# A change to a kernel

A Trainium2 kernel in raw Bass. Each change is traced through the code before it is run; then its result is given, and at the end why.

## The inputs

From the reference program:

~~~python
kernel_name = 'mk_cond_resid_d2_seqx_r4_aac9f7'
~~~

The reference program's inputs, by name, type and shape:

~~~text
x: float32 [8, 512, 256]
cond_256: float32 [8, 64]
L0_cond_Wqkv: float32 [768, 256]
L0_cond_bqkv: float32 [768]
L0_cond_Wout: float32 [256, 256]
L0_cond_bout: float32 [256]
L0_cond_Wc1: float32 [256, 320]
L0_cond_bc1: float32 [256]
L0_cond_Wc2: float32 [16, 256]
L0_cond_bc2: float32 [16]
L0_cond_We1: float32 [256, 64]
L0_cond_be1: float32 [256]
L0_cond_We2: float32 [256, 256]
L0_cond_be2: float32 [256]
L0_cond_ln_g: float32 [256]
L0_cond_ln_b: float32 [256]
L1_cond_rms_w: float32 [256]
L1_cond_wg_W: float32 [256, 8]
L1_cond_wg_b: float32 [8]
L1_cond_gg_W: float32 [64, 8]
L1_cond_gg_b: float32 [8]
L1_cond_W1: float32 [8, 256, 512]
L1_cond_b1: float32 [8, 512]
L1_cond_W2: float32 [8, 512, 512]
L1_cond_b2: float32 [8, 512]
L1_cond_W3: float32 [8, 512, 256]
L1_cond_b3: float32 [8, 256]
~~~

## The kernel

This version passes the check below. Parts that the changes do not touch are left out, as marked.

~~~python
import math
from contextlib import ExitStack
import numpy as np
import concourse.bass as bass
from concourse import mybir
P = 128
B, S, E = 8, 512, 256
H, HD = 16, 16
CD = 64
NX, M = 8, 512
T = B * S
ET = E // P
TT = S // P
G = 4
NG = H // G
HW = 32
SUM = HD
# ... lines 18 to 29 left out
TS = 256
TILES_MAX = 2 * T // TS + NX - 1
CAP = T + TS
ROW = E + 16
VW = E + HD
CW, DEST = E, E + NX
# ... lines 36 to 40 left out
WSCALE = 16.0
MT = M // P
SUB = TS // P
SNAPSHOT = B - 3
EARLY = (2 * (SNAPSHOT + 1) * S - NX * (TS - 1)) // TS + 1
# ... lines 46 to 48 left out
F16 = mybir.dt.float16
# ... lines 50 to 86 left out
def program(nc, dram, out):
    with ExitStack() as ctx:
        def sb(name, shape, dt=F32):
            return ctx.enter_context(nc.sbuf_tensor(name, shape, dt))
        banks = [ctx.enter_context(nc.psum_tensor(f"bank{i}", [P, 512], F32)) for i in range(8)]
        xs = nc.dram_tensor("xs", [NX * CAP + TS, ROW], F32).ap()
        parts_dram = nc.dram_tensor("parts_dram", [2, 2 * E, S], F16).ap()
        model(nc, ctx, dram, sb, banks, xs, parts_dram, out)
# ... lines 95 to 101 left out
def after(engine, semaphore, count):
    if not (isinstance(count, int) and count == 0):
        engine.wait_ge(semaphore, count)
# ... lines 105 to 121 left out
    15: [("c1", 1, 1)],
}
SETUP_PLAN = {-27: ["cond"], -18: ["wog"], -17: ["fp"], 1: ["fpT"], 2: ["gg"], 3: ["field"], 5: ["fa"]}
# ... lines 125 to 130 stand in the diff
TAIL = {0: [("ot", 3)], 1: [("at", 1)], 2: [("op", 0), ("op", 1)], 3: [("op", 2), ("op", 3)], 7: [("count", 0)]}
TABLE_AT = {(FINAL - 2, 0): 0, (FINAL - 2, 1): 1, (FINAL - 1, 0): 2, (FINAL - 1, 1): 3,
            (FINAL, 0): 4, (FINAL, 1): 5, (FINAL + 1, 0): 6}
RANK_AT = {FINAL + 6 + 2 * n: (1 + n // 2, n % 2) for n in range(2 * AHEAD - 1)}
SPLIT_AT = {FINAL + 4 + n: (n // 4, n % 4) for n in range(4 * AHEAD)}
# ... lines 136 to 164 left out
def model(nc, ctx, dram, sb, banks, xs, parts_dram, out):
    def sem(name):
        return ctx.enter_context(nc.semaphore(name))
    arena = sb("arena", [P, NX, 2, WEIGHTS], F16)
# ... lines 169 to 177 stand in the diff
    y = sb("y", [P, 2, SUB, E])
    tag = sb("tile_tag", [P, 2, SUB, ROW - E])
    y_dest = sb("y_dest", [P, 2, SUB], I32)
# ... lines 181 to 192 left out
    high, low, at = {}, {}, 0
    for n in SPLIT:
        width = VW if n == "wv" else E
        high[n], low[n] = (carve(raw_words.bitcast(F16), at + c * ET * width, [P, ET, width]) for c in range(2))
        at += 2 * ET * width
    lg = carve(raw_words, at // 2, [B, S])
    owned = [carve(raw_words, at // 2 + S, [P, EARLY, NX]), carve(raw_words, 0, [P, TILES_MAX + 2, 2 * NX])]
    product_of = [carve(raw_words, at // 2 + S + EARLY * NX, [P, EARLY, NX]),
                  carve(raw_words, 2 * NX * (TILES_MAX + 2), [P, TILES_MAX + 2, 2 * NX])]
    early = hh[0][:, :, :, :].rearrange("p r m n -> p (r m n)").bitcast(F32)
# ... lines 203 to 209 stand in the diff
    b3_words = b3[:, :, :].rearrange("p x e -> p (x e)")
    oT, vsum, bvx = carve(b3_words, 0, [P, S]), carve(b3_words, S, [P, E]), carve(b3_words, S + E, [P, VW])
    shift = carve(b3_words[:, S + E + VW:S + E + VW + S].bitcast(F16), 0, [G, 2, S])
# ... lines 213 to 218 left out
    w = {n: carve(region_, at, SHAPES[n]) for region_, at, n in (
        (pr_words, 0, "wq"), (pr_words, ET * E, "wk"), (hl_words[1], 0, "pe"), (x_words, 0, "bo"))}
    w.update(wo=wox[:, :, 0:E], bv=bvx[:, 0:E], b3=b3)
    for name, words, at in (("small", small, 0), ("cond", hl_words[0], 0), ("norm", hh_words, 0),
                            ("coh", pr_words, 2 * ET * E), ("field", pr_words, 4 * ET * E)):
# ... lines 224 to 234 left out
    ident = sb("ident16", [P, P], F16)
    ones16, tri16 = sb("ones16", [P, P], F16), sb("tri16", [P, P], F16)
    mx = sb("mx", [P, 2, TT, G])
# ... lines 238 to 244 stand in the diff
    squared_rows = sb("squared", [P, TT, E], BF16)
    squared = [squared_rows[:, t, :] for t in range(TT)]
    ssq, ms, rstd, power = (sb(n, [P, TT]) for n in ("ssq", "ms", "rstd", "power"))
    best_logit, total, inverse, first_key, second_key = (
        sb(n, [P, TT]) for n in ("best_logit", "total", "inverse", "first_key", "second_key"))
    top = sb("top", [P, 2, TT])
    hot = sb("hot", [P, 2, TT, NX])
    logit, gate, left, key, row, part = (sb(n, [P, TT, NX]) for n in ("logit", "gate", "left", "key", "row", "part"))
    both = sb("both", [P, TT, NX], F16)
    picked = sb("picked", [P, 2, TT, NX])
    NO = TILES_MAX + 2
# ... lines 256 to 261 left out
    tables = [{n: sb(f"{n}{c}", [P, size], I32) for n in ("expert", "rank", "row")} for c, size in enumerate((EARLY, NO))]
    def entry(name, i):
        late = not isinstance(i, int) or i >= EARLY
        return tables[late][name][0:1, bass.ds(i, 1)]
    x_in, xr_in = sem("x_in"), sem("xr_in")
    first_in, second_in, third_in, fourth_in = (sem(n + "_in") for n in ("first", "second", "third", "fourth"))
    w_high, w_low, wg_set, wgr_set, boc_set = sem("w_high"), sem("w_low"), sem("wg_set"), sem("wgr_set"), sem("boc_set")
    cleared, ones_set, bank_cleared = sem("cleared"), sem("ones_set"), sem("bank_cleared")
    max_set, field_exp, field_set = sem("max_set"), sem("field_exp"), sem("field_set")
    fp_set = sem("fp_set")
    x_hi, x_lo = sem("x_hi"), sem("x_lo")
    parts_high, parts_done = sem("parts_high"), sem("parts_done")
    parts_out, stack_in = sem("parts_out"), sem("stack_in")
    lower_out, lower_in = sem("lower_out"), sem("lower_in")
    a_ready, a_read, b_ready, b_read = sem("a_ready"), sem("a_read"), sem("b_ready"), sem("b_read")
    mx_split, shift_in = sem("mx_split"), sem("shift_in")
    slots_free, out_copied = sem("slots_free"), sem("out_copied")
    misc_ready, misc_read = [sem("ready0"), sem("ready1")], [sem("read0"), sem("read1")]
    z_ready, ez_ready, coh_set = sem("z_ready"), sem("ez_ready"), sem("coh_set")
    fv_set, faded, xr_ready = sem("fv_set"), sem("faded"), sem("xr_ready")
    gates_kept = sem("gates_kept")
    squares, logit_link, logits_set, gate_exp = sem("squares"), sem("logit_link"), sem("logits_set"), sem("gate_exp")
    best_set, hot_set, row_link, picked_set = sem("best_set"), sem("hot_set"), sem("row_link"), sem("picked_set")
    v_set, vhalf_set, vpart_set = sem("v_set"), sem("vhalf_set"), sem("vpart_set")
    marked, placed, scattered = sem("marked"), sem("placed"), sem("scattered")
    slot_set = sem("slot_set")
# ... lines 288 to 294 stand in the diff
    lo = [sem(f"lo{i}") for i in range(2)]
    y_made, y_done, y_out = sem("y_made"), sem("y_done"), [sem("y_out0"), sem("y_out1")]
    tag_in = [sem(f"tag_in{i}") for i in range(2)]
    b3_in = sem("b3_in")
# ... lines 299 to 305 stand in the diff
        for i in range(UNROLLED):
            body(i, i % 2, i // 2 + 1)
        engine.wait_ge(late_set, 1)
        with engine.Fori(0, (TILES_MAX - UNROLLED) // 2) as pair:
# ... lines 310 to 315 left out
    def lows_before(rank, half):
        return 4 * (rank - 1) + 2 * half + 2
    def evicted(engine, t):
        side, no = USES[t]
        engine.wait_ge(misc_read[side], no + 1)
    @block.sync
    def _(sp):
        def load(names, done):
            for n in names:
                sp.dma_start(w[n][tuple(slice(None) for _ in w[n].shape)], dram[n]).then_inc(done, 16)
        def load_x(b):
            sp.dma_start(xT[:, :, :], dram["xT"][:, :, b * S:(b + 1) * S]).then_inc(x_in, 16)
        def write_parts(n, b):
            i, done = PROJECTIONS[n], lower_out if b == 0 and n < 2 else parts_out
            sp.wait_ge(parts_done, 4 * b + n + 1)
            after(sp, stack_in, READS * b)
# ... lines 332 to 335 left out
        def read_first_stacks():
            for upper, written, done in ((0, lower_out, lower_in), (1, parts_out, stack_in)):
                pairs = slice(upper * PAIRS // 2, (upper + 1) * PAIRS // 2)
# ... lines 339 to 341 left out
        def read_stacks(b, j):
# ... lines 343 to 345 left out
            read_stack(b, j, slice(0, PAIRS), stack_in)
        def read_stack(b, j, pairs, done):
            for half in range(2):
                r = slice(half * ROW_HALF + j * HD, half * ROW_HALF + (j + 1) * HD)
                for stack, c, first in ((q, Q_PARTS[j], 0), (k, K_PARTS[j], E)):
                    here = parts_dram[c][first:first + E, :].rearrange("(i two d) n -> two d i n", two=2, d=HD)
                    sp.dma_start(stack[r, b % 2, pairs, :], here[half][:, pairs, :]).then_inc(done, 16)
        def store_shift(g, b):
            evicted(sp, ("mt", g, b))
            for half in range(2):
                r = half * ROW_HALF + STACK
                sp.dma_start(q[r:r + 1, b % 2, 2 * g:2 * g + 2, :], shift[2 * half:2 * half + 2, g % 2, :])\
                    .then_inc(shift_in, 16)
        def keep_rows(b):
            evicted(sp, ("op", 3, b))
            sp.dma_start(out[b * S:(b + 1) * S, :].rearrange("(t p) e -> p t e", p=P), rows[:, :, 0:E])\
                .then_inc(rows_kept, 16)
        def load_rank(rank, half):
            if rank > 0:
                sp.wait_ge(split_lo, lows_before(rank, half))
# ... lines 366 to 374 stand in the diff
        def fill(end):
            sp.dma_start(xs[bass.ds(end, S + TS), :].rearrange("(p r) n -> p r n", r=PADS), dram["pads"])\
                .then_inc(filled, 16)
# ... lines 378 to 384 left out
        for s in range(FIRST, LAST):
# ... lines 386 to 402 left out
            if s == -1:
                sp.dma_start(xs[NX * CAP:NX * CAP + TS, :].rearrange("(p r) n -> p r n", r=TS // P),
                             dram["pads"][:, 0:TS // P, :]).then_inc(filled, 16)
            if s == FINAL + 2:
                sp.wait_ge(early_set, 1)
                evicted(sp, ("c1", 1, B - 1))
                load_rank(0, 0)
                load_rank(0, 1)
            if s in RANK_AT:
# ... lines 412 to 438 stand in the diff
                sp.wait_ge(v_set, TT * B)
                sp.wait_ge(shift_in, 32 * B * NG)
                sp.dma_start(b3[:, :, :], dram["b3"]).then_inc(b3_in, 16)
            if r is not None and r + 1 < NX:
# ... lines 443 to 445 left out
            if now is not None and 4 <= now < 8:
                sp.wait_ge(ends_set, 1)
                for e in range(2 * (i - 4), 2 * (i - 3)):
                    fill(sp.value_load(iend[0:1, e:e + 1], min_val=0, max_val=NX * CAP - S - TS))
            if now == UNROLLED - 1:
                sp.wait_ge(scattered, 16 * 2 * TT * B)
# ... lines 452 to 458 stand in the diff
    def _(pool):
        def split_x(b):
            pool.wait_ge(x_hi, b + 1)
            nc.gpsimd.tensor_tensor(x_low[:, b % 2, :, :], xT[:, :, :], x_high[:, b % 2, :, :], ALU.subtract)\
                .then_inc(x_lo, 1)
        def split_projection(i, b):
            evicted(pool, ("pj", i, b))
            after(pool, parts_out, written_before(b))
# ... lines 467 to 470 left out
            nc.gpsimd.tensor_tensor(parts[:, 1, i, :], full[:, i, :], parts[:, 0, i, :], ALU.subtract)\
                .then_inc(parts_done, 1)
        def fade(i, b):
            evicted(pool, ("ot", 2 * i + 1, b))
            c = slice(i * E // 2, (i + 1) * E // 2)
            pool.wait_ge(fv_set, b + 1)
            nc.gpsimd.tensor_tensor(att[:, :, c], att[:, :, c], fv[:, :, c], ALU.add).then_inc(faded, 1)
        def field_values(b):
            evicted(pool, ("vs", 0, b))
            evicted(pool, ("fa", 0, 0))
            after(pool, faded, 2 * b)
            nc.gpsimd.tensor_tensor(fv[:, :, :], vsum[:, None, :].to_broadcast([P, TT, E]),
                                    fa[:, :, b:b + 1].to_broadcast([P, TT, E]), ALU.mult).then_inc(fv_set, 1)
        def bias_values(i, b):
            evicted(pool, ("v", i, b))
# ... lines 486 to 490 left out
        def sum_values(b):
            pool.wait_ge(v_set, TT * (b + 1))
            evicted(pool, ("gg", 0, 0))
# ... lines 494 to 498 left out
        def scale_logits(b):
# ... lines 500 to 505 left out
            nc.gpsimd.tensor_tensor(logit[:, :, :], rows[:, :, E:E + NX], rstd[:, :, None].to_broadcast([P, TT, NX]),
                                    ALU.mult).then_inc(logit_link, 1)
            pool.wait_ge(logit_link, n + 3)
            evicted(pool, ("gg", 0, 0))
            nc.gpsimd.tensor_tensor(logit[:, :, :], logit[:, :, :], gbias[:, b:b + 1, :].to_broadcast([P, TT, NX]),
                                    ALU.add).then_inc(logits_set, 1)
        def lower_logits(b):
            pool.wait_ge(best_set, b + 1)
            nc.gpsimd.tensor_tensor(logit[:, :, :], logit[:, :, :], best_logit[:, :, None].to_broadcast([P, TT, NX]),
                                    ALU.subtract).then_inc(logits_set, 1)
        def mark(b):
            pool.wait_ge(hot_set, b + 1)
            nc.gpsimd.tensor_tensor(both[:, :, :], hot[:, 0, :, :], hot[:, 1, :, :], ALU.add).then_inc(marked, 1)
        def weigh_rows(b):
            n = 2 * b
            pool.wait_ge(marked, b + 1)
            nc.gpsimd.tensor_tensor(part[:, :, :], gate[:, :, :], inverse[:, :, None].to_broadcast([P, TT, NX]), ALU.mult)\
                .then_inc(row_link, 1)
# ... lines 524 to 532 stand in the diff
            pool.wait_ge(v_set, TT * (b + 1))
            nc.gpsimd.tensor_copy(xr[:, :, E:E + NX], v[:, b % 2, :, H, 0:NX]).then_inc(gates_kept, 1)
        def add_out_bias(i):
            nc.gpsimd.tensor_tensor(xr[:, i, 0:E], xr[:, i, 0:E], w["bo"][:, :], ALU.add).then_inc(xr_ready, 1)
        def targets(b):
            pool.wait_ge(placed, b + 1)
# ... lines 539 to 549 stand in the diff
                nc.gpsimd.tensor_tensor(hl[which][:, par, m, :], hf[which][:, m, :], hh[which][:, par, m, :],
                                        ALU.subtract).then_inc(lo[which], 1)
                if which == 1 and m == MT - 2 and not (isinstance(i, int) and i == 0):
                    pool.wait_ge(y_done, i)
                    after(pool, y_out[par], (nth - 1) * 16 * SUB)
        def scatter_result(par):
            for s in range(SUB):
                pool.indirect_dma_start(out=out, out_offset=bass.IndirectOffsetOnAxis(ap=y_dest[:, par, s:s + 1], axis=0),
# ... lines 558 to 564 stand in the diff
        nc.gpsimd.memset(bvx[:, E + NX:VW], 0.0).then_inc(cleared, 1)
        nc.gpsimd.memset(high["wv"][:, :, E + NX:VW], 0.0).then_inc(cleared, 1)
        nc.gpsimd.memset(low["wv"][:, :, E + NX:VW], 0.0).then_inc(cleared, 1)
        pool.wait_ge(second_in, 16 * len(SECOND_LOADS))
        nc.gpsimd.tensor_copy(ident[:, :], w["ident"][:, :]).then_inc(cleared, 1)
        nc.gpsimd.tensor_scalar(region[:, :], w["count"][:, 0:NX], float(CAP), None, ALU.mult).then_inc(cleared, 1)
        nc.gpsimd.tensor_copy(tri16[:, :], w["tri"][:, :]).then_inc(cleared, 1)
        for s in range(FIRST, LAST):
            b, at = s // SLOTS, s % SLOTS
            if at == 1 and 0 <= b < B:
                evicted(pool, ("coh", 0, b))
                nc.gpsimd.tensor_scalar(z[:, :, :], z[:, :, :], -88.0, None, ALU.max).then_inc(z_ready, 1)
            if at == 2:
                if 0 <= b - 1 < B:
                    fade(1, b - 1)
                if 0 <= b < B:
                    pool.wait_ge(ez_ready, b + 1)
                    nc.gpsimd.tensor_scalar(coh[:, b % 2, :, :], ez[:, :, :], 1e-8 / KEEP, (1.0 + 1e-8) / KEEP,
                                            ALU.mult, ALU.add).then_inc(coh_set, 1)
# ... lines 584 to 653 left out
        pool.wait_ge(y_done, TILES_MAX)
        pool.wait_ge(y_out[TILES_MAX % 2], 16 * SUB * (TILES_MAX // 2))
        scatter_result((TILES_MAX - 1) % 2)
        for par in range(2):
            pool.wait_ge(y_out[par], 16 * SUB * ((TILES_MAX + 1 - par) // 2))
        pool.wait_ge(scattered, 16 * 2 * TT * B)
    @block.tensor
    def _(pe):
# ... lines 662 to 683 left out
        def pv(s):
# ... lines 685 to 688 left out
            if s % SLOTS == 0:
                pe.wait_ge(cleared, 11)
                pe.wait_ge(bank_cleared, 1)
                pe.wait_ge(v_set, TT * (s // SLOTS + 1))
            for h in range(G):
                last = nc.tensor.matmul(pv_bank[HW * h:HW * h + SUM + 1, :], v[:, par, jt, g * G + h, :], pr[:, jt, h, :],
                                        start=(jt == 0), stop=(jt == TT - 1), tile_position=(0, HW * h))
            last.then_inc(slots_free, 1)
        def inputs_ready(t):
# ... lines 698 to 700 left out
            if what == "v":
                pe.wait_ge(wg_set, 2)
                pe.wait_ge(cleared, 11)
# ... lines 704 to 728 left out
            elif what == "mt":
                pe.wait_ge(mx_split, b * NG + i + 1)
                pe.wait_ge(cleared, 11)
# ... lines 732 to 740 left out
            elif what == "count":
                pe.wait_ge(marked, b + 1)
                pe.wait_ge(cleared, 12)
# ... lines 744 to 749 left out
        def turned(m, src):
            for t in range(TT):
                last = nc.tensor.transpose(m[:, t * P:(t + 1) * P], src(t), w["ident"][:, :])
            return last
        def product(t):
# ... lines 755 to 759 left out
            if what in ("pj", "c1"):
                n = "wc1x" if what == "c1" else "wq" if i < ET else "wk"
                f = slice(i % ET * P, (i % ET + 1) * P)
                for e in range(ET):
                    last = thirds(m[:, :], high[n][:, e, f], low[n][:, e, f], x_high[:, b % 2, e, :], x_low[:, b % 2, e, :],
                                  e == 0, e == ET - 1, False)
            elif what == "v":
                r = slice(i * P, (i + 1) * P)
                for e in range(ET):
                    last = thirds(m[:, 0:VW], high["wv"][:, e, :], low["wv"][:, e, :], x_high[:, b % 2, e, r],
                                  x_low[:, b % 2, e, r], e == 0, e == ET - 1, True)
            elif what == "cond":
                for f in range(ET):
                    nc.tensor.matmul(m[:, f * B:(f + 1) * B], w["we1"][:, f * P:(f + 1) * P], w["cT"][:, :],
                                     start=(f == 0), stop=True, skip_group_check=True)
                    last = nc.tensor.matmul(m[:, (ET + f) * B:(ET + f + 1) * B], w["wc1c"][:, f * P:(f + 1) * P],
                                            w["cT"][:, :], start=False, stop=True, skip_group_check=True)
            elif what == "wog":
# ... lines 778 to 781 left out
                for e in range(ET):
                    last = nc.tensor.matmul(m[:, ET * NX:(ET + 1) * NX], bocr[:, e, :], wgr[:, e, :],
                                            start=False, stop=(e == ET - 1), skip_group_check=True)
            elif what == "gg":
                for c in range(B):
                    last = nc.tensor.matmul(m[:, c * NX:(c + 1) * NX], crep[:, c, :], w["gg"][:, :],
                                            start=(c == 0), stop=True, skip_group_check=True)
            elif what == "fp":
                for e in range(ET):
                    last = nc.tensor.matmul(m[0:B, 0:E], e1[:, e, :], w["we2"][:, e, :], start=(e == 0), stop=(e == ET - 1))
            elif what == "fpT":
                for e in range(ET):
                    last = nc.tensor.transpose(m[:, e * B:(e + 1) * B], fp[:, e * P:(e + 1) * P], w["ident"][0:B, 0:B])
            elif what == "field":
                for e in range(ET):
                    last = nc.tensor.matmul(m[0:B, :], fpT[:, e, :], w["pe"][:, e, :], start=(e == 0), stop=(e == ET - 1))
            elif what == "fa":
                for t2 in range(TT):
                    last = nc.tensor.transpose(m[:, t2 * B:(t2 + 1) * B], lg[:, t2 * P:(t2 + 1) * P], w["ident"][0:B, 0:B])
            elif what == "coh":
                for t2 in range(TT):
                    for e in range(ET):
                        last = nc.tensor.matmul(m[:, t2 * H:(t2 + 1) * H], hT[:, e, t2 * P:(t2 + 1) * P],
                                                w["wc2"][:, e, :], start=(t2 == 0 and e == 0), stop=(e == ET - 1),
                                                skip_group_check=True)
            elif what == "vs":
                last = nc.tensor.matmul(m[:, 0:E], ones[:, :], vpart[:, :], start=True, stop=True)
            elif what == "mt":
                turned_shift = m[0:G, 0:S // 2].bitcast(F16)
                for t2 in range(TT):
                    last = nc.tensor.transpose(turned_shift[:, t2 * P:(t2 + 1) * P], mxp[:, i % 2, t2, :], ident[:, :])
            elif what == "ot":
                last = turned(m, lambda t2: oT[:, t2 * P:(t2 + 1) * P])
            elif what == "at":
                last = turned(m, lambda t2: att[:, t2, i * P:(i + 1) * P])
            elif what == "op":
                for e in range(ET):
                    last = nc.tensor.matmul(m[:, 0:E + NX], attT[:, e, i * P:(i + 1) * P], wox[:, e, :],
                                            start=(e == 0), stop=(e == ET - 1))
            elif what == "count":
                marks = both[:, :, :].rearrange("p t e -> p (t e)")
                nc.tensor.matmul(m[:, 0:TT * NX], tri16[:, :], marks, start=True, stop=True, skip_group_check=True)
                for t2 in range(1, TT + 1):
# ... lines 825 to 846 stand in the diff
                if m % 2 == 0 and not (isinstance(i, int) and i == 0):
                    pe.wait_ge(full_set[which], (i - 1) * MT + m + 2)
                out = layer[which][m // 2][:, m % 2 * TS:(m % 2 + 1) * TS]
                c = slice(m * P, (m + 1) * P)
                for k in range(K):
                    if which == 1 and m == 0:
                        pe.wait_ge(lo[0], i * MT + k + 1)
                    ah, al = (xh[:, k, :], xl[:, k, :]) if which == 0 else (hh[0][:, par, k, :], hl[0][:, par, k, :])
                    for n, (a, part) in enumerate(((ah, 0), (ah, 1), (al, 0))):
# ... lines 856 to 861 stand in the diff
            for s in range(SUB):
                r = slice(s * P, (s + 1) * P)
                for k in range(MT):
                    if s == 0:
                        pe.wait_ge(lo[1], i * MT + k + 1)
                    ah, al = hh[1][:, par, k, r], hl[1][:, par, k, r]
                    for n, (a, part) in enumerate(((ah, 0), (ah, 1), (al, 0))):
                        last = nc.tensor.matmul(y_bank[:, s * E:(s + 1) * E], a,
                                                weights("w3", part, e, k, slice(0, E)),
                                                start=(k == 0 and n == 0),
                                                stop=(k == MT - 1 and n == 2), skip_group_check=True)
            last.then_inc(made[2], 1)
        def rank_of(i):
            return pe.value_load(entry("rank", i), min_val=0, max_val=NX - 1)
# ... lines 876 to 881 left out
        for s in range(FIRST, LAST):
            scores(s, (0, 1))
            if scored(s - 1):
                pv(s - 1)
            for t in shift_task(s):
                product(t)
# ... lines 888 to 908 stand in the diff
            hidden(1, i, par, rank_of(i))
            if now == 1:
                pe.wait_ge(out_copied, B * NG)
            if now != 0:
                final(i - 1, 1 - par, rank_of(i - 1))
# ... lines 914 to 917 left out
        final(TILES_MAX - 1, (TILES_MAX - 1) % 2, rank_of(TILES_MAX - 1))
    @block.scalar
    def _(act):
# ... lines 921 to 924 left out
        def split_weights(n):
            act.wait_ge(*((first_in, 16 * len(FIRST_LOADS)) if n in FIRST_LOADS else (third_in, 16 * len(THIRD_LOADS))))
            nc.scalar.activation(high[n][:, :, 0:E], w[n][:, :, :], ACT.Copy, scale=PSCALE).then_inc(w_high, 1)
        def split_x(b):
# ... lines 929 to 932 left out
            nc.scalar.activation(x_high[:, b % 2, :, :], xT[:, :, :], ACT.Copy).then_inc(x_hi, 1)
        def take(t):
            what, i, b = t
            if what == "pj":
# ... lines 937 to 939 left out
                after(act, parts_done, 4 * b)
# ... lines 941 to 946 left out
            elif what == "v":
# ... lines 948 to 951 left out
                nc.scalar.activation(v[:, b % 2, i, :, 0:HD], m[:, 0:VW].rearrange("p (h d) -> p h d", d=HD), ACT.Copy,
                                     scale=1.0 / PSCALE).then_inc(done, 1)
            elif what == "at":
                m, done = ready(t)
                nc.scalar.activation(attT[:, i, :], m[:, :], ACT.Copy).then_inc(done, 1)
            elif what == "cond":
# ... lines 958 to 960 left out
                for f in range(ET):
                    last = nc.scalar.activation(cbias[:, f, :], m[:, (ET + f) * B:(ET + f + 1) * B], ACT.Identity,
                                                bias=w["bc1"][:, f:f + 1])
                last.then_inc(done, 1)
# ... lines 965 to 968 left out
        def copy_out(s):
# ... lines 970 to 974 left out
            nc.scalar.activation(oT[:, :], pv_bank[:, :], ACT.Copy).then_inc(out_copied, 1)
        def exps(s, ns):
            for n in ns:
                no = s * G + n
                if n == 0:
                    after(act, slots_free, max(s - TT + 1, 0))
                act.wait_ge(b_ready, no + 1)
                nc.scalar.activation(pr[:, s % TT, n, :], b_bank[no % B_RING][:, :], ACT.Exp, scale=SCALE).then_inc(b_read, 1)
        def square_rows(t, b):
            evicted(act, ("op", t, b))
            nc.scalar.activation(squared[t], rows[:, t, 0:E], ACT.Square, accum_out=ssq[:, t:t + 1]).then_inc(squares, 1)
# ... lines 986 to 988 left out
        def split_quarter(rank, c):
# ... lines 990 to 992 left out
                act.wait_ge(x_lo, B)
            elif (rank, c) == (7, 0):
                act.wait_ge(faded, 2 * B)
# ... lines 996 to 1005 stand in the diff
                act.wait_ge(made[which], i * MT + m // 2 * 2 + 2)
                if not (isinstance(i, int) and i < 1):
                    act.wait_ge(lo[which], (i - 1) * MT + m + 1)
                nc.scalar.activation(hf[which][:, m, :], layer[which][m // 2][:, m % 2 * TS:(m % 2 + 1) * TS],
                                     ACT.Relu, bias=bias[which][:, bass.ds(e, 1), m], scale=1.0 / WSCALE)\
                    .then_inc(full_set[which], 1)
                if splits is not None and m % 2 == 1:
                    split_quarter(splits, m // 2 + 2 * which)
        def load(names, done):
            for n in names:
                act.dma_start(w[n][tuple(slice(None) for _ in w[n].shape)], dram[n]).then_inc(done, 16)
# ... lines 1017 to 1021 left out
        for s in range(FIRST, LAST):
# ... lines 1023 to 1025 left out
                split_weights("wv")
            if scored(s):
                exps(s, (0, 1))
            if at % TT == 0 and scored(s - 1):
# ... lines 1030 to 1036 stand in the diff
            for t in tasks(s):
                take(t)
            if at == 1 and 0 <= b < B:
                act.wait_ge(z_ready, b + 1)
# ... lines 1041 to 1064 stand in the diff
        turns(act, body)
    @block.vector
    def _(dve):
        V = nc.vector
# ... lines 1069 to 1088 left out
        def take(t):
# ... lines 1090 to 1106 left out
            elif what == "fp":
# ... lines 1108 to 1111 left out
                chain(V.tensor_scalar(fp[:, :], fp[:, :], st[:, 1:2], None, ALU.subtract))
# ... lines 1113 to 1129 left out
            elif what == "coh":
                after(dve, ez_ready, b)
                V.tensor_tensor(z[:, :, :], m[:, 0:TT * H].rearrange("p (t h) -> p t h", t=TT),
                                w["bc2"][:, None, :].to_broadcast([P, TT, H]), ALU.add).then_inc(done, 1)
            elif what == "vs":
                after(dve, fv_set, b)
                V.tensor_copy(vsum[:, :], m[:, 0:E]).then_inc(done, 1)
            elif what == "mt":
                if b * NG + i >= 2:
                    dve.wait_ge(shift_in, 32 * (b * NG + i - 1))
                V.tensor_copy(shift[:, i % 2, :], m[0:G, 0:S // 2].bitcast(F16)).then_inc(done, 1)
            elif what == "op":
# ... lines 1142 to 1148 stand in the diff
                                      m[:, 0:TT * NX].rearrange("p (t e) -> p t e", t=TT), ALU.add))
                V.tensor_tensor(start[:, :], start[:, :], m[:, TT * NX:(TT + 1) * NX], ALU.add).then_inc(done, 1)
                dve.wait_ge(done, no + 1)
                if b == B - 2:
                    V.tensor_copy(iend[:, :], start[:, :]).then_inc(ends_set, 1)
            elif what == "ot":
                dve.wait_ge(coh_set, b + 1)
# ... lines 1156 to 1165 left out
        def route_batch(step, b):
# ... lines 1167 to 1169 left out
            elif step == 1:
                dve.wait_ge(gate_exp, b + 1)
                if b > 0:
                    dve.wait_ge(row_link, 2 * b)
# ... lines 1174 to 1207 left out
        def early_table(step):
# ... lines 1209 to 1237 left out
            elif step == 6:
# ... lines 1239 to 1241 left out
                V.scalar_tensor_tensor(tables[0]["row"][:, :], w["count"][:, 0:n], float(TS), number[:, 0:n],
                                       ALU.mult, ALU.subtract).then_inc(early_set, 1)
        def late_table(step):
            n, here = NO, slice(NX, 2 * NX)
            if step == 0:
                chain(V.tensor_tensor(counted[:, :], start[:, :], region[:, :], ALU.subtract))
                chain(V.scalar_tensor_tensor(counted[:, :], fulls[:, :], -float(TS), counted[:, :], ALU.mult, ALU.add))
                chain(V.tensor_scalar(icount[:, :], counted[:, :], float(TS - 1), None, ALU.add))
                chain(V.tensor_scalar(icount[:, :], icount[:, :], TS.bit_length() - 1, None, ALU.arith_shift_right))
                chain(V.tensor_copy(rest[:, :], icount[:, :]))
            elif step == 1:
                running(ends[:, here], rest)
                chain(V.tensor_scalar(ends[:, here], ends[:, here], ends[:, NX - 1:NX], None, ALU.add))
                chain(V.tensor_tensor(moved[:, here], ends[:, here], rest[:, :], ALU.subtract))
                chain(V.tensor_tensor(moved[:, here], moved[:, here], fulls[:, :], ALU.subtract))
                chain(V.scalar_tensor_tensor(moved[:, here], moved[:, here], float(TS), region[:, :], ALU.mult, ALU.subtract))
# ... lines 1258 to 1265 left out
            elif step == 4:
                look_up(number[:, :], moved, n, 2 * NX)
                chain(V.tensor_scalar(used[:, :], w["count"][:, :], ends[:, 2 * NX - 1:2 * NX], None, ALU.is_lt))
                chain(V.scalar_tensor_tensor(number[:, :], w["count"][:, :], float(TS), number[:, :], ALU.mult, ALU.subtract))
                chain(V.scalar_tensor_tensor(number[:, :], number[:, :], float(-NX * CAP), used[:, :], ALU.add, ALU.mult))
                V.tensor_scalar(tables[1]["row"][:, :], number[:, :], float(NX * CAP), None, ALU.add).then_inc(late_set, 1)
        def split_weights(n):
# ... lines 1273 to 1282 stand in the diff
                if m == 0 and not (isinstance(i, int) and i < 2):
                    dve.wait_ge(made[which + 1], (i - 1) * (MT if which == 0 else 1))
                nc.vector.tensor_copy(hh[which][:, par, m, :], hf[which][:, m, :]).then_inc(hi[which], 1)
                if splits is not None and m % 2 == 1:
                    split_quarter(splits, m // 2 + 2 * which)
        def take_final(i, par, nth):
            e = dve.value_load(entry("expert", i), min_val=0, max_val=NX - 1)
            dve.wait_ge(made[2], i + 1)
            after(dve, y_out[par], (nth - 1) * 16 * SUB)
            for s in range(SUB):
                last = nc.vector.scalar_tensor_tensor(y[:, par, s, :], y_bank[:, s * E:(s + 1) * E], 1.0 / WSCALE,
                                                      w["b3"][:, bass.ds(e, 1), :].rearrange("p a n -> p (a n)"),
                                                      ALU.mult, ALU.add)
            last.then_inc(y_made, 1)
            dve.wait_ge(tag_in[par], 16 * nth)
            dve.wait_ge(y_made, i + 1)
            for s in range(SUB):
                nc.vector.tensor_scalar(y[:, par, s, :], y[:, par, s, :], tag[:, par, s, bass.ds(e, 1)], None, ALU.mult)
            nc.vector.tensor_copy(y_dest[:, par, :], tag[:, par, :, DEST - E]).then_inc(y_done, 1)
        def split_quarter(rank, c):
# ... lines 1303 to 1307 left out
            elif (rank, c) == (2, 0):
                dve.wait_ge(b_ready, FINAL * G)
# ... lines 1310 to 1318 left out
            V.scalar_tensor_tensor(lo_part, raw_quarter(c), WSCALE, hi_part, ALU.mult, ALU.subtract).then_inc(split_lo, 1)
        def set_units(half):
            r = slice(half * ROW_HALF + HW, (half + 1) * ROW_HALF)
# ... lines 1322 to 1325 left out
        V.tensor_tensor(x_low[:, 0, :, :], xT[:, :, :], x_high[:, 0, :, :], ALU.subtract).then_inc(x_lo, 1)
# ... lines 1327 to 1336 left out
        V.scalar_tensor_tensor(low["wv"][:, :, E:E + NX], wgr[:, :, :], PSCALE, high["wv"][:, :, E:E + NX],
                               ALU.mult, ALU.subtract).then_inc(wg_set, 1)
        set_units(1)
        dve.wait_ge(cleared, 11)
        chain(V.tensor_copy(start[:, :], region[:, :]))
        for s in range(FIRST, LAST):
# ... lines 1343 to 1356 left out
                early_table(TABLE_AT[s, 0])
            if scored(s + LEAD):
                reduce_head(s + LEAD, 2)
# ... lines 1360 to 1383 stand in the diff
                route_batch(1, B - 1)
                route_batch(2, B - 1)
            elif now == 8:
# ... lines 1387 to 1397 left out
            else:
                take_final(i - 1, 1 - par, nth if par else nth - 1)
            if now == 3:
                take(("op", 2, B - 1))
                take(("op", 3, B - 1))
# ... lines 1403 to 1408 stand in the diff
                late_table(1)
            elif now == 9:
                late_table(3)
        turns(dve, body)
        take_final(TILES_MAX - 1, (TILES_MAX - 1) % 2, (TILES_MAX - 1) // 2 + 1)
# ... lines 1414 to 1431 left out
def arranged(i):
    def cols(a):
        return np.asarray(a).reshape(-1, P).T
    def rows(a):
# ... lines 1436 to 1443 left out
    dest = np.arange(T, dtype=np.float32).reshape(-1, P).T
    pads = np.zeros((P * PADS, ROW), np.float32)
    pads[:, DEST] = T + np.arange(P * PADS) % TS
# ... lines 1447 to 1450 left out
    return {
        "xT": rows(x.T), "x": x.reshape(T // P, P, E).transpose(1, 0, 2),
# ... lines 1453 to 1476 left out
~~~

## The check

Each version is built for the chip and then run in the instruction-level simulator with its race detector on. The run must end, and the outputs must be finite and agree with the reference within bounds. A version can fail by a data race, a semaphore race, a deadlock, NaN or inf, wrong values, a read of memory that it has not written, or a refusal by the build. The simulator fills memory that was never written with NaN and refuses most reads of bytes that still belong to an earlier tile.

## Change 1, to the kernel above

~~~diff
--- before.py
+++ after.py
@@ -125,6 +125,7 @@
 ROUTE_AT = {(9, 0): 0, (10, 1): 1, (11, 0): 2, (11, 1): 3, (12, 0): 4, (13, 1): 5}
 SLOTS = NG * TT
 BIAS_AT = {14: 14, 15: 15, 0: 16, 1: 17}
+SENT_AT = {8: 0, 10: 1}
 LEAD = 6
 FIRST, LAST = -28, B * SLOTS
 FINAL = (B - 1) * SLOTS
@@ -169,9 +170,7 @@
     def room(first, last):
         return arena[:, first:last, :, :].rearrange("p r c n -> p (r c n)")
     raw = sb("raw", [P, 2, HALF])
-    x_tile = sb("x_tile", [P, SUB, E])
-    x_parts = sb("x_parts", [P, 2, ET, TS], F16)
-    xh, xl = x_parts[:, 0, :, :], x_parts[:, 1, :, :]
+    x_parts = [sb(f"x_parts{i}", [P, 2, ET, TS], F16) for i in range(2)]
     hf = [sb(f"hf{i}", [P, MT, TS]) for i in range(2)]
     hh = [sb(f"hh{i}", [P, 2, MT, TS], F16) for i in range(2)]
     hl = [sb(f"hl{i}", [P, 2, MT, TS], F16) for i in range(2)]
@@ -203,7 +202,7 @@
     crep = early[0:CD, :].rearrange("c (b p) -> c b p", p=P)
     vhalf = early[:, 0:2 * E].rearrange("p (t h d) -> p t h d", t=2, d=HD)
     vpart = early[:, 2 * E:3 * E]
-    x_words = x_parts[:, :, :, :].rearrange("p c e n -> p (c e n)").bitcast(F32)
+    x_words = x_parts[0][:, :, :, :].rearrange("p c e n -> p (c e n)").bitcast(F32)
     ones, z, ez = carve(x_words, E, [P, P]), carve(x_words, E + P, [P, TT, H]), carve(x_words, E + P + TT * H, [P, TT, H])
     y_words = y[:, :, :, :].rearrange("p r s e -> p (r s e)")
     fp, sq = carve(y_words, 0, [B, E]), carve(y_words, E, [B, E])
@@ -238,7 +237,8 @@
     mxp = sb("mxp", [P, 2, TT, G], F16)
     coh = sb("coh", [P, 2, TT, H])
     div, rdiv = sb("div", [P, TT, G]), sb("rdiv", [P, TT, G])
-    rows = sb("rows", [P, TT, ROW])
+    rows, sent = sb("rows", [P, TT, E + NX]), sb("sent", [P, TT, ROW])
+    sent_parts = sent[:, :, 0:E].bitcast(F16).rearrange("p t (c e) -> p t c e", c=2)
     slot, place = sb("slot", [P, 2, TT], I32), sb("place", [P, 2, TT])
     start, region = sb("start", [P, NX]), sb("region", [P, NX])
     iend = sb("iend", [P, NX], I32)
@@ -288,7 +288,8 @@
     rows_kept, ends_set, filled = sem("rows_kept"), sem("ends_set"), sem("filled")
     link = sem("link")
     raw_in = [sem("raw_half0"), sem("raw_half1")]
-    tile_in, tile_turned, tile_hi, tile_lo = sem("tile_in"), sem("tile_turned"), sem("tile_hi"), sem("tile_lo")
+    tile_in, tile_read = [sem(f"tile_in{i}") for i in range(2)], sem("tile_read")
+    sent_high, sent_low = sem("sent_high"), sem("sent_low")
     made = [sem(f"layer{i}") for i in range(3)]
     full_set = [sem(f"full{i}") for i in range(2)]
     hi = [sem(f"hi{i}") for i in range(2)]
@@ -299,7 +300,7 @@
     split_hi, split_lo = sem("split_hi"), sem("split_lo")
     early_set, late_set = sem("early_set"), sem("late_set")
     a_bank, b_bank, pv_bank, misc = banks[0:3], banks[3:5], banks[5], banks[6:8]
-    layer, t_bank, y_bank = [banks[1:3], banks[3:5]], banks[0], banks[5]
+    layer, y_bank = [banks[1:3], banks[3:5]], banks[5]
     bias = [w["b1"], w["b2"]]
     block = ctx.enter_context(nc.Block())
     def turns(engine, body):
@@ -366,9 +367,10 @@
             e = sp.value_load(order[0:1, rank:rank + 1], min_val=0, max_val=NX - 1)
             here = dram["we"][:, bass.ds(e, 1), half * HALF:(half + 1) * HALF].rearrange("p a n -> p (a n)")
             sp.dma_start(raw[:, half, :], here).then_inc(raw_in[half], 16)
-        def load_tile(i):
+        def load_tile(i, par):
             row = sp.value_load(entry("row", i), min_val=0, max_val=NX * CAP)
-            sp.dma_start(x_tile[:, :, :], xs[bass.ds(row, TS), 0:E].rearrange("(s p) e -> p s e", p=P)).then_inc(tile_in, 16)
+            sp.dma_start(x_parts[1 - par][:, :, :, :].rearrange("p c e n -> p (c e) n"),
+                         xs.bitcast(F16)[bass.ds(row, TS), 0:2 * E], transpose=True).then_inc(tile_in[par], 16)
         def load_tag(i, par):
             row = sp.value_load(entry("row", i), min_val=0, max_val=NX * CAP)
             sp.dma_start(tag[:, par, :, :], xs[bass.ds(row, TS), E:ROW].rearrange("(s p) n -> p s n", p=P)).then_inc(tag_in[par], 16)
@@ -412,27 +414,23 @@
                 load_rank(*RANK_AT[s])
             if s == FINAL + 9:
                 sp.wait_ge(scattered, 16 * 2 * TT * (SNAPSHOT + 1))
-                load_tile(0)
+                load_tile(0, 0)
                 load_tag(0, 0)
             if s == FINAL + 13:
-                sp.wait_ge(tile_turned, 1)
-                load_tile(1)
+                sp.wait_ge(xr_ready, TT * B)
+                sp.wait_ge(fv_set, B)
+                sp.wait_ge(coh_set, B)
+                load_tile(1, 1)
         load_rank(AHEAD, 1)
-        sp.wait_ge(tile_turned, 2)
-        load_tile(2)
         def body(i, par, nth):
             now, r = i if isinstance(i, int) else None, split_rank(i)
-            if now is None:
-                sp.wait_ge(tile_turned, i + 2)
-                load_tile(i + 2)
+            sp.wait_ge(tile_read, i + 2)
+            load_tile(i + 2, par)
             if now != 0:
                 after(sp, y_done, i - 1)
                 load_tag(i, par)
             if r is not None and r + 1 < NX:
                 load_rank(r + 1, 0)
-            if now is not None and now + 3 < EARLY:
-                sp.wait_ge(tile_turned, i + 3)
-                load_tile(i + 3)
             if now == 0:
                 evicted(sp, ("ot", 3, B - 1))
                 sp.wait_ge(fv_set, B)
@@ -452,7 +450,7 @@
         turns(sp, body)
         for par in range(2):
             sp.wait_ge(tag_in[par], 16 * ((TILES_MAX + 1 - par) // 2))
-        sp.wait_ge(tile_in, 16 * (TILES_MAX + 2))
+            sp.wait_ge(tile_in[par], 16 * ((TILES_MAX + 3 - par) // 2))
         sp.wait_ge(rows_kept, 16 * B)
         sp.wait_ge(filled, 16 * (NX + 1))
     @block.gpsimd
@@ -524,9 +522,10 @@
             evicted(pool, ("count", 0, b))
             nc.gpsimd.tensor_tensor(picked[:, :, :, :], hot[:, :, :, :], row[:, None, :, :].to_broadcast([P, 2, TT, NX]),
                                     ALU.mult).then_inc(picked_set, 1)
-            nc.gpsimd.tensor_copy(rows[:, :, DEST], w["dest"][:, b * TT:(b + 1) * TT])
+            after(pool, scattered, 16 * 2 * TT * b)
+            nc.gpsimd.tensor_copy(sent[:, :, DEST], w["dest"][:, b * TT:(b + 1) * TT])
             pool.wait_ge(row_link, n + 1)
-            nc.gpsimd.tensor_tensor(rows[:, :, CW:CW + NX], both[:, :, :], part[:, :, :], ALU.mult).then_inc(row_link, 1)
+            nc.gpsimd.tensor_tensor(sent[:, :, CW:CW + NX], both[:, :, :], part[:, :, :], ALU.mult).then_inc(row_link, 1)
         def keep_gate_inputs(b):
             pool.wait_ge(xr_in, 16 * (b + 1))
             pool.wait_ge(third_in, 16 * len(THIRD_LOADS))
@@ -539,11 +538,12 @@
             nc.gpsimd.tensor_copy(slot[:, :, :], place[:, :, :]).then_inc(slot_set, 1)
             pool.wait_ge(slot_set, b + 1)
             pool.wait_ge(row_link, 2 * b + 2)
+            pool.wait_ge(sent_low, 2 * (b + 1))
         def scatter(first, last):
             for n in range(first, last):
                 i, t = divmod(n, TT)
                 pool.indirect_dma_start(out=xs, out_offset=bass.IndirectOffsetOnAxis(ap=slot[:, i, t:t + 1], axis=0),
-                                        in_=rows[:, t, :], in_offset=None).then_inc(scattered, 16)
+                                        in_=sent[:, t, :], in_offset=None).then_inc(scattered, 16)
         def take_hidden(which, i, par, nth=None):
             for m in range(MT):
                 pool.wait_ge(hi[which], i * MT + m + 1)
@@ -558,7 +558,7 @@
                                         in_=y[:, par, s, :], in_offset=None, compute_op=ALU.add).then_inc(y_out[par], 16)
         nc.gpsimd.memset(ones[:, :], 1.0).then_inc(cleared, 1)
         nc.gpsimd.memset(v[:, :, :, 0:H, SUM:SUM + 1], 1.0).then_inc(cleared, 1)
-        nc.gpsimd.memset(rows[:, :, :], 0.0).then_inc(cleared, 1)
+        nc.gpsimd.memset(sent[:, :, :], 0.0).then_inc(cleared, 1)
         nc.gpsimd.memset(ssq[:, :], 0.0).then_inc(cleared, 1)
         nc.gpsimd.memset(ones16[:, :], 1.0).then_inc(cleared, 1)
         nc.gpsimd.memset(power[:, :], -0.5).then_inc(cleared, 1)
@@ -825,22 +825,15 @@
                     last = nc.tensor.matmul(m[:, t2 * NX:(TT + 1) * NX], ones16[:, :], marks[:, 0:(TT + 1 - t2) * NX],
                                             start=False, stop=(t2 == TT), skip_group_check=True)
             last.then_inc(misc_ready[side], 1)
-        def turn(i):
-            pe.wait_ge(tile_in, (i + 1) * 16)
-            after(pe, tile_lo, i)
-            for e in range(ET):
-                for s in range(SUB):
-                    last = nc.tensor.transpose(t_bank[:, (e * SUB + s) * P:(e * SUB + s + 1) * P],
-                                               x_tile[:, s, e * P:(e + 1) * P], w["ident"][:, :])
-            last.then_inc(tile_turned, 1)
         def weights(name, part, e, k, cols):
             first, width = LAYERS[name]
             at = first + k * width + cols.start
             return arena[:, bass.ds(e, 1), part, at:at + cols.stop - cols.start].rearrange("p a n -> p (a n)")
-        def hidden(which, i, par, e):
+        def hidden(which, i, par, e, nth=None):
             name, K = ("w1", ET) if which == 0 else ("w2", MT)
             if which == 0:
-                pe.wait_ge(tile_lo, i + 1)
+                pe.wait_ge(tile_in[par], nth * 16)
+                xh, xl = (x_parts[1 - par][:, c, :, :] for c in range(2))
                 if isinstance(i, int) and i == 0:
                     pe.wait_ge(split_lo, 4)
             for m in range(MT):
@@ -856,6 +849,8 @@
                         last = nc.tensor.matmul(out, weights(name, part, e, k, c), a,
                                                 start=(k == 0 and n == 0),
                                                 stop=(k == K - 1 and n == 2), skip_group_check=True)
+                        if which == 0 and m == 0 and k == 0 and n == 0:
+                            last.then_inc(tile_read, 1)
                 last.then_inc(made[which], 1)
         def final(i, par, e):
             after(pe, y_made, i)
@@ -888,21 +883,16 @@
             scores(s, (2, 3))
             for t in tasks(s):
                 product(t)
-            if s == FINAL + 12:
+            if s == FINAL + 14:
                 pe.wait_ge(a_read, B * SLOTS * G)
-                turn(0)
-            elif s == FINAL + 14:
-                hidden(0, 0, 0, rank_of(0))
-            elif s == FINAL + 15:
-                turn(1)
+                hidden(0, 0, 0, rank_of(0), 1)
         pv(LAST - 1)
         def body(i, par, nth):
             now = i if isinstance(i, int) else None
             next_rank = rank_of(i + 1)
             if now is not None and i + 1 < NX:
                 pe.wait_ge(split_lo, 4 * (i + 2))
-            hidden(0, i + 1, 1 - par, next_rank)
-            turn(i + 2)
+            hidden(0, i + 1, 1 - par, next_rank, nth + par)
             if now in (0, 3):
                 for t in tail_tasks(now):
                     product(t)
@@ -996,10 +986,10 @@
                 evicted(act, ("op", 3, B - 1))
             nc.scalar.activation(arena[:, rank, 0, c * QUARTER:(c + 1) * QUARTER], raw_quarter(c), ACT.Copy, scale=WSCALE)\
                 .then_inc(split_hi, 1)
-        def take_turned(i):
-            act.wait_ge(tile_turned, i + 1)
-            after(act, made[0], i * MT)
-            nc.scalar.activation(xh[:, :, :].rearrange("p e n -> p (e n)"), t_bank[:, :], ACT.Copy).then_inc(tile_hi, 1)
+        def send_high(b):
+            evicted(act, ("op", TT - 1, b))
+            after(act, scattered, 16 * 2 * TT * b)
+            nc.scalar.activation(sent_parts[:, :, 0, :], rows[:, :, 0:E], ACT.Copy).then_inc(sent_high, 1)
         def take_hidden(which, i, par, splits=None):
             e = act.value_load(entry("expert", i), min_val=0, max_val=NX - 1)
             for m in range(MT):
@@ -1030,7 +1020,9 @@
                 copy_out(s - 1)
             if 4 <= at < 8 and 0 <= b - 1 < B:
                 square_rows(at - 4, b - 1)
-            if at == 10 and 0 <= b - 1 < B:
+            if at == 8 and 0 <= b - 1 < B:
+                send_high(b - 1)
+            elif at == 10 and 0 <= b - 1 < B:
                 weigh(b - 1)
             if scored(s):
                 exps(s, (2, 3))
@@ -1041,24 +1033,21 @@
                 nc.scalar.activation(ez[:, :, :], z[:, :, :], ACT.Exp, scale=-1.0).then_inc(ez_ready, 1)
             if at == 4 and 0 < b + 2 < B:
                 split_x(b + 2)
-            if s == FINAL + 13:
-                act.wait_ge(xr_ready, TT * B)
-                take_turned(0)
-            elif s == FINAL + 15:
+            if s == FINAL + 15:
                 take_hidden(0, 0, 0)
             if s in SPLIT_AT:
                 split_quarter(*SPLIT_AT[s])
         copy_out(LAST - 1)
-        take_turned(1)
         def body(i, par, nth):
             r, now = split_rank(i), i if isinstance(i, int) else None
             take_hidden(0, i + 1, 1 - par, r)
-            take_turned(i + 2)
             if now == 2:
                 take(("at", 1, B - 1))
             if now == 4:
                 for t in range(TT):
                     square_rows(t, B - 1)
+            elif now == 5:
+                send_high(B - 1)
             elif now == 6:
                 weigh(B - 1)
             take_hidden(1, i, par, r)
@@ -1142,7 +1131,6 @@
                 dve.wait_ge(gates_kept, b + 1)
                 dve.wait_ge(xr_ready, TT * b + i + 1)
                 after(dve, rows_kept, 16 * b)
-                after(dve, scattered, 16 * 2 * TT * b)
                 V.tensor_tensor(rows[:, i, 0:E + NX], m[:, 0:E + NX], xr[:, i, :], ALU.add).then_inc(done, 1)
             elif what == "count":
                 chain(V.tensor_tensor(row[:, :, :], start[:, None, :].to_broadcast([P, TT, NX]),
@@ -1273,10 +1261,10 @@
             dve.wait_ge(w_high, SPLIT.index(n) + 1)
             V.scalar_tensor_tensor(low[n][:, :, 0:E], w[n][:, :, :], PSCALE, high[n][:, :, 0:E], ALU.mult, ALU.subtract)\
                 .then_inc(w_low, 1)
-        def take_turned(i):
-            dve.wait_ge(tile_hi, i + 1)
-            nc.vector.tensor_tensor(xl[:, :, :].rearrange("p e n -> p (e n)"), t_bank[:, :],
-                                    xh[:, :, :].rearrange("p e n -> p (e n)"), ALU.subtract).then_inc(tile_lo, 1)
+        def send_low(half, b):
+            r = slice(half * TT // 2, (half + 1) * TT // 2)
+            dve.wait_ge(sent_high, b + 1)
+            V.tensor_tensor(sent_parts[:, r, 1, :], rows[:, r, 0:E], sent_parts[:, r, 0, :], ALU.subtract).then_inc(sent_low, 1)
         def take_hidden(which, i, par, splits=None):
             for m in range(MT):
                 dve.wait_ge(full_set[which], i * MT + m + 1)
@@ -1360,24 +1348,22 @@
                 reduce_head(s + LEAD, 3)
             for t in tasks(s):
                 take(t)
+            if at in SENT_AT and 0 <= b - 1 < B:
+                send_low(SENT_AT[at], b - 1)
             if (at, 1) in ROUTE_AT and 0 <= b - 1 < B:
                 route_batch(ROUTE_AT[at, 1], b - 1)
             if (s, 1) in TABLE_AT:
                 early_table(TABLE_AT[s, 1])
-            if s == FINAL + 13:
-                take_turned(0)
-            elif s == FINAL + 15:
+            if s == FINAL + 15:
                 take_hidden(0, 0, 0)
             if s in SPLIT_AT:
                 split_quarter(*SPLIT_AT[s])
-        take_turned(1)
         def body(i, par, nth):
             r, now = split_rank(i), i if isinstance(i, int) else None
             if now == 3:
                 take(("op", 0, B - 1))
                 take(("op", 1, B - 1))
             take_hidden(0, i + 1, 1 - par, r)
-            take_turned(i + 2)
             if now == 5:
                 route_batch(0, B - 1)
             elif now == 6:
@@ -1403,6 +1389,9 @@
             elif now == 6:
                 route_batch(3, B - 1)
                 route_batch(4, B - 1)
+            elif now == 5:
+                send_low(0, B - 1)
+                send_low(1, B - 1)
             elif now == 7:
                 take(("count", 0, B - 1))
             elif now == 8:
~~~

### Trace

1. The hunks, in order.
- `SENT_AT = {8: 0, 10: 1}` is new. `x_tile` goes; `x_parts` becomes two buffers of 2048 bytes. `x_words` sits in `x_parts[0]`.
- `rows` shrinks to E+NX; `sent` [P, TT, ROW] is new, with an F16 view `sent_parts`.
- Semaphores: `tile_in` becomes a pair; `tile_read`, `sent_high`, `sent_low` are new; `tile_turned`, `tile_hi`, `tile_lo` and `t_bank` go.
- SP: `load_tile` becomes a transposing DMA; the waits at FINAL+13 and in `body` change, with the closing waits.
- Pool: DEST and CW go to `sent`; `targets` waits `sent_low`; scatter reads `sent`.
- PE: `turn` goes; `hidden` waits `tile_in[par]` and increments `tile_read`.
- Act and DVE: `take_turned` goes; `send_high` and `send_low` come; the `op` eviction loses its `scattered` wait.

2. Layout. `sent[:, :, 0:E].bitcast(F16)` is 512 halves per row, split c=2 by e=256: highs 0..255, lows 256..511. The DRAM row has ROW=272 words, so `xs.bitcast(F16)[.., 0:2*E]` takes exactly those 512 halves. Transposed [256, 512] is four 128-row blocks by 256. The destination `p (c e) n` is [128, 4, 256]; block 0 and 1 are the highs for e=0,1, and 2 and 3 the lows. `hidden` takes `x_parts[1 - par][:, c]`, so xh is c=0. The orders agree.

3. Is the transfer legal? The Trainium skill allows a DMA transpose from an SP queue, 2-byte dtype, into SBUF, partition multiple of 16. F16, 256 rows and 512 columns meet this. The skill's corruption warning concerns two streams; every transpose printed is issued by SP, so there is one. How the builder takes a 3-D destination and a register row is not printed.

4. Buffer reuse. Can tile i+2 overwrite a tile still being read? SP body i does `sp.wait_ge(tile_read, i + 2)` then fills `x_parts[1 - par]`, the buffer of tile i. `tile_read` rises on the first matmul of each layer-1 call only, which looks too early. Count: `hidden(0,0)` gives 1, and PE body i's `hidden(0, i+1)` gives i+2. So the wait is met by the first matmul of tile i+1, after all matmuls of tile i. The skill states that MATMULs complete in program order, and x is the moving operand, so LDWEIGHTS pull-ahead does not touch it. Tile i is finished.

5. Counts of `tile_in`. Tile 0: nth=1, wait 16. Body 0: `nth + par` = 1, tile 1 on `tile_in[1]`, 16. Body 1: nth=1, par=1, 2, tile 2 on `tile_in[0]`, 32. Body 16: nth=9, tile 17, 9th odd tile. TILES_MAX is 64+7=71? Recheck: T=4096, 2T/TS=32, plus 7 is 39. Loads are tiles 0..40: 21 even, 20 odd; `(42 - par)//2` is 21 and 20. The last SP wait, body 38, is 40; PE's `hidden(0, 39)` makes it 40. All balance.

6. Table edge. EARLY=(6144-2040)//256+1=17. `entry` picks the early table for integers under 17. The old code's loads of i+3<17 and dynamic loads of i+2 fit UNROLLED=15. Now body 14 loads tile 16 from the early table, and dynamic body 15 loads 17 from the late one after `late_set`. No index is skipped.

7. `x_parts[0]` still holds bo, ones, z, ez until tile 1 arrives. SP waits `xr_ready` 32 (bo's last read), `fv_set` 8 (ones was read by `vs`) and `coh_set` 8 (z and ez read). Tile 0 goes into `x_parts[1]`, which holds nothing else. Could the `xr_ready` wait block SP before it issues the x rows for the last batch? The old Act waited for the same count at FINAL+13. SP's issue of that load is among the left-out lines, so a small risk remains.

8. Does the new SP wait in `body` starve weights? PE body i needs `split_lo` 4(i+2), rank i+1, while SP is blocked on `tile_read` i+2. The code before the bodies loads through rank AHEAD=3, and body i issues rank i+4 afterwards, so rank i+1 was requested earlier. No cycle.

9. `sent` reuse. Writers for batch b: Act `send_high` waits `scattered` 128b; Pool's DEST copy and its CW write stand behind the same wait; DVE waits `sent_high` b+1 and inherits it. Scatter follows `sent_low` 2(b+1) and `row_link`. The first Act write follows Pool's memset through the `op` eviction, since DVE waited `cleared` 11 before its loop. `slot` is rewritten in `targets`, after Pool's own wait in `weigh_rows`.

10. `rows` without the `scattered` wait. Readers of batch b: Act's squares and `send_high` precede `sent_high` on Act's FIFO, which DVE waited for; `send_low` is DVE's own, and DVE's waits on `link` in the routing after it cover its read; Pool's `scale_logits` read precedes `logits_set`, which routing consumes; SP's store is covered by `rows_kept`. DVE's write for b+1 is ordered.

11. The removed `turn(0)` also carried `early_set` to PE, since `tile_in` followed SP's wait. Now `rank_of(0)` runs before the `tile_in` wait. The remaining order: PE waits `a_read` in full just before; the score maxima `reduce_head` run on DVE through slot FINAL+9, after the table's last step at FINAL+1. Who increments `a_read` is in left-out lines; DVE's reduction is the natural reader. Act's expert load at FINAL+15 follows `b_ready`, which descends from the shifts DVE made after the table. Ordered.

12. PSUM. Bank 0 is simply unused after the scores; `hidden(0,0)` writes banks 1 and 2 after the `a_read` wait. `hidden(1,0)` writes banks 3 and 4 after `lo[0]`, which follows Act's exps at FINAL+15. No new overlap.

13. Tail. DVE evicts op 0..3 in body 3; Act squares in 4, `send_high` in 5, DVE `send_low` in 5 after `take_final`; routing ends later, so `targets` meets 16. The `elif now == 5` arm sits in the chain begun by `now == 3`, which has no other 5. Numerics are the same high/low split, done before the move; the first E words of the pads are zeros in either dtype.

14. Space grows 4352-128=4224 bytes; the total cannot be formed from the printed lines.

15. Weighing: no fault was found. The riskiest access is the transposed load over a live `x_parts` buffer, closed by `sp.wait_ge(tile_read, i + 2)` with in-order matmuls. Residual doubt lies in the builder's handling of the transpose, space, and the SP wait at FINAL+13. The forecast is a pass.

Verdict before the run: it passes the check (chance of passing: 75 in 100).

### Result

The version passed the check. It also gave the right result on a Trainium2 chip.

## Why change 1 passed

A near version failed with a semaphore race:

~~~text
SemaphoreRace: SP (I-663) increments semaphore 166:tile_in from 32 to 48 and is not ordered after PE (I-7473)'s wait for it >= 32, which can be met by SP (I-616) (incremented it to 32) and also by this update: on hardware the wait may pass after either.
~~~

From that version to this one (the hunks that bear on the fault; one other is left out):

~~~diff
--- before.py
+++ after.py
@@ -289,5 +289,6 @@
     link = sem("link")
     raw_in = [sem("raw_half0"), sem("raw_half1")]
-    tile_in, sent_high, sent_low = sem("tile_in"), sem("sent_high"), sem("sent_low")
+    tile_in, tile_read = [sem(f"tile_in{i}") for i in range(2)], sem("tile_read")
+    sent_high, sent_low = sem("sent_high"), sem("sent_low")
     made = [sem(f"layer{i}") for i in range(3)]
     full_set = [sem(f"full{i}") for i in range(2)]
@@ -370,5 +371,5 @@
             row = sp.value_load(entry("row", i), min_val=0, max_val=NX * CAP)
             sp.dma_start(x_parts[1 - par][:, :, :, :].rearrange("p c e n -> p (c e) n"),
-                         xs.bitcast(F16)[bass.ds(row, TS), 0:2 * E], transpose=True).then_inc(tile_in, 16)
+                         xs.bitcast(F16)[bass.ds(row, TS), 0:2 * E], transpose=True).then_inc(tile_in[par], 16)
         def load_tag(i, par):
             row = sp.value_load(entry("row", i), min_val=0, max_val=NX * CAP)
@@ -424,5 +425,5 @@
         def body(i, par, nth):
             now, r = i if isinstance(i, int) else None, split_rank(i)
-            sp.wait_ge(made[0], (i + 1) * MT)
+            sp.wait_ge(tile_read, i + 2)
             load_tile(i + 2, par)
             if now != 0:
@@ -829,8 +830,8 @@
             at = first + k * width + cols.start
             return arena[:, bass.ds(e, 1), part, at:at + cols.stop - cols.start].rearrange("p a n -> p (a n)")
-        def hidden(which, i, par, e):
+        def hidden(which, i, par, e, nth=None):
             name, K = ("w1", ET) if which == 0 else ("w2", MT)
             if which == 0:
-                pe.wait_ge(tile_in, (i + 1) * 16)
+                pe.wait_ge(tile_in[par], nth * 16)
                 xh, xl = (x_parts[1 - par][:, c, :, :] for c in range(2))
                 if isinstance(i, int) and i == 0:
@@ -849,4 +850,6 @@
                                                 start=(k == 0 and n == 0),
                                                 stop=(k == K - 1 and n == 2), skip_group_check=True)
+                        if which == 0 and m == 0 and k == 0 and n == 0:
+                            last.then_inc(tile_read, 1)
                 last.then_inc(made[which], 1)
         def final(i, par, e):
@@ -883,5 +886,5 @@
             if s == FINAL + 14:
                 pe.wait_ge(a_read, B * SLOTS * G)
-                hidden(0, 0, 0, rank_of(0))
+                hidden(0, 0, 0, rank_of(0), 1)
         pv(LAST - 1)
         def body(i, par, nth):
@@ -890,5 +893,5 @@
             if now is not None and i + 1 < NX:
                 pe.wait_ge(split_lo, 4 * (i + 2))
-            hidden(0, i + 1, 1 - par, next_rank)
+            hidden(0, i + 1, 1 - par, next_rank, nth + par)
             if now in (0, 3):
                 for t in tail_tasks(now):
~~~

The easiest break was the completion count of two transposing loads in flight. In the near version every load raised one `tile_in`, and body 0 sent tile 2 after `sp.wait_ge(made[0], (i + 1) * MT)`, that is 4: tile 0's layer was finished, so its buffer was free. But nothing there showed that PE had passed its wait of 32 for tile 1. The message reports exactly that: an increment from 32 to 48 not ordered after a wait for at least 32. The pairing with tiles 1 and 2 is read from the values.

Here `sp.wait_ge(tile_read, i + 2)` orders the send after the first matmul of tile i+1, which stands behind PE's wait for that tile. It still protects the buffer, since matmuls complete in order and tile i's come earlier. `tile_in[par]` keeps tiles 0 and 1 apart, which are sent with no wait on PE between them. On one semaphore, tile 2 raises `tile_in[0]` from 16 to 32 only after PE passed 16.

The rule behind the message is that an increment able to meet an earlier wait must be ordered after it, or after the increments that the wait counted. The DMA page agrees: with a shared semaphore, a later transfer's early engine counts can fill the wait. The chip run's right result is reported for this version; the near version has no chip run shown.

The trace in hindsight. The forecast was right. Steps 4 and 5 carry it: `tile_read` reaches i+2 behind PE's wait for tile i+1, and the parity counts balance at 21 and 20 loads. Neither asks which increments can meet a wait, so the semaphore race was closed only in effect. One false figure: step 5's "64+7=71" is 32+7=39, which the step itself corrected. `UNROLLED=15` and `AHEAD=3` are not printed; the first follows from the old load limits, the second is an inference. Step 8 rests on the left-out `split_rank`, step 11 on the left-out `a_read` increment. The pass settles the doubts about the transposed operand, space and the SP wait at FINAL+13.

To carry over. When loads in flight share a completion semaphore, check that each later load is sent after the consumer's earlier wait on it has passed, or after the loads which that wait counts have completed, not merely after the buffer is free; a semaphore per slot plus an increment from an instruction behind that wait gives this order.
